# A change to a kernel

A Trainium2 kernel in raw Bass. Each change is traced through the code before it is run; then its result is given, and at the end why.

## The inputs

From the reference program:

~~~python
kernel_name = 'mk_xattn_ffn_d2_seqx_r4_72fc23'
~~~

The reference program's inputs, by name, type and shape:

~~~text
x: float32 [4, 512, 256]
ctx_1024: float32 [4, 512, 256]
L0_xattn_Wq: float32 [256, 256]
L0_xattn_bq: float32 [256]
L0_xattn_Wk: float32 [256, 256]
L0_xattn_bk: float32 [256]
L0_xattn_Wv: float32 [256, 256]
L0_xattn_bv: float32 [256]
L0_xattn_Wo: float32 [256, 256]
L0_xattn_bo: float32 [256]
L0_ffn_W_up: float32 [1024, 256]
L0_ffn_W_down: float32 [256, 1024]
L0_ffn_W_q: float32 [512, 256]
L0_ffn_keys: float32 [4, 64, 2, 64]
L0_ffn_down_embed: float32 [1024, 256]
L0_ffn_up_embed: float32 [1024, 256]
L1_xattn_Wq: float32 [256, 256]
L1_xattn_Wk: float32 [256, 256]
L1_xattn_Wv: float32 [256, 256]
L1_ffn_ln_gamma: float32 [256]
L1_ffn_ln_beta: float32 [256]
L1_ffn_gate_w: float32 [8, 256]
L1_ffn_w1: float32 [8, 512, 256]
L1_ffn_w2: float32 [8, 256, 512]
~~~

## The kernel

This version passes the check below. Parts that the changes do not touch are left out, as marked.

~~~python
from collections import Counter, namedtuple
from contextlib import ExitStack
import numpy as np
import concourse.bass as bass
from concourse import mybir
ALU = mybir.AluOpType
ACT = mybir.ActivationFunctionType
AX = mybir.AxisListType.X
F32 = mybir.dt.float32
F32R = mybir.dt.float32r
F16 = mybir.dt.float16
U32 = mybir.dt.uint32
P = 128
B, T, D = 4, 512, 256
TT, KC = T // P, D // P
H, DH = 16, 16
HG = 4
NG = H // HG
NU = NG * TT
NPAIR = H // 2
SCALE = DH ** -0.5
BIAS, UNITS = 0.1, 10
HALF = 64
BROW = 3 * DH
NB = 2 * TT
# ... lines 26 to 35 stand in the diff
NE = 1024
EC = NE // P
RH, NK, RD = 4, 64, 64
NX = NE // NK
YK = NK // 2
DELTA = 2.0 ** -22
NTL = B * TT
FRONT, YBANK = 6, 7
RING, KEEP = 3, (3, 3, 2, 3)
ME, MF = 8, 512
MC = MF // P
# ... lines 47 to 54 left out
TAB = {"expert": (0, ME), "upto": (ME, (ME - 1) * ME), "tile": (ME + (ME - 1) * ME, NTILE)}
# ... lines 56 to 59 left out
def shape_constants():
# ... lines 61 to 76 left out
    low = np.stack([(i % HALF) // DH == part for part in (1, 2)], 1).astype(np.float32)
# ... lines 78 to 80 left out
        at, n = TAB[name]
        tab[:, at:at + n] = value
    put("expert", e)
    put("upto", (e[None, :] <= e[:-1, None]).reshape(-1))
    put("tile", np.arange(NTILE))
    put("row", i[:, None])
    put("base", CAP * e)
    put("token", P * np.arange(B * TT)[None, :] + i[:, None])
    return {
        "c_tab": tab, "c_before": (i[:, None] < i[None, :]).astype(np.float16),
        "c_ident": np.eye(P, dtype=np.float32),
        "c_dist": np.abs(i[:, None] - i[None, :]).astype(np.float32),
# ... lines 93 to 99 stand in the diff
PREPARE = {**halves(-21, "k"), **halves(-17, "q"), **halves(-13, "v")}
PREPARE[-21] += (("xt", 0, None),)
PREPARE[-20] += (("xt", 1, None),)
PREPARE_SECOND = whole({-16: ("k", 0), -15: ("k", 1), -14: ("xt", 0), -13: ("xt", 1), -12: ("q", 0), -11: ("q", 1), -10: ("v", 0), -9: ("v", 1)})
FINISH = {**whole({20: ("on", 0), 21: ("on", 1)}), **halves(23, "wo")}
FINISH_2 = {**whole({20: ("on", 0), 21: ("on", 1)}), **halves(22, "wo")}
FINISH_LAST = whole({21: ("on", 0), 22: ("on", 1), 23: ("wo", 0), 24: ("wo", 1)})
ROUTE = whole({23: ("gt", 0), 24: ("gt", 1), 25: ("gl", 0), 31: ("rk", 0)})
ROUTE_LAST = whole({25: ("gt", 0), 26: ("gt", 1), 27: ("gl", 0), 31: ("rk", 0)})
# ... lines 109 to 115 stand in the diff
BUSY = {LASTU + 5: 2, LASTU + 13: 3}
STEPS = (range(-HG, LASTU + 9), range(-HG, LASTU + 18))
PREPARE_1 = whole({-18: ("k", 0), -17: ("k", 1), -14: ("xt", 0), -13: ("xt", 1), -12: ("q", 0), -11: ("q", 1), -10: ("v", 0), -9: ("v", 1)})
PREPARED = ((None, PREPARE_1, PREPARE, PREPARE), (None, PREPARE_SECOND, PREPARE, PREPARE))
STACKS = (None, 10, 12, 12)
NEXT_CTX = ((2, -9), (-HG, -9))
# ... lines 122 to 127 stand in the diff
            nonlocal n, rounded
# ... lines 129 to 144 stand in the diff
            add("first", kind, 0, i)
        for U in STEPS[L]:
            steps.setdefault(U, [])
            extra = []
            for b in range(B):
                prepare = PREPARED[L][b]
                if b and U - NU * b in prepare:
                    extra += [(kind, b, i, half) for kind, i, half in prepare[U - NU * b]]
                extra += [(kind, b, i, half) for kind, i, half in CLOSED[L][b].get(U - NU * b, ())]
            if L == 0 and U in START:
                extra.append((START[U][0], 0, START[U][1], None))
# ... lines 156 to 164 stand in the diff
            if U == -1:
                if L == 0:
                    add(U, "v", 0, 0)
                add(U, "m", 0, 0)
                if L == 0:
                    add(U, "v", 0, 1)
            if U == 2:
                add(U, "m", 0, 1)
# ... lines 173 to 179 stand in the diff
        if 0 <= s - 3 < NTL:
            order += [("at", s - 3, 0), ("at", s - 3, 1)]
        if s + 2 < NTL:
            order.append(("sim", s + 2, 0))
        if s % 2 and (s + 3) // 2 < NTL // 2:
            order.append(("xt", (s + 3) // 2, 0))
        if s in (13, 14):
            order.append(("k", 0, s - 13))
        if s == 15:
            order += [("v", 0, 0), ("v", 0, 1), ("cx", 0, 0), ("cx", 0, 1), ("q", 0, 0), ("q", 0, 1)]
        if 2 <= s + 1 < NTL:
# ... lines 191 to 208 left out
def build(nc, a, out):
    ctx = ExitStack()
    with ctx:
        sb = lambda name, shape, dt=F32: ctx.enter_context(nc.sbuf_tensor(name, shape, dt))
        sem = lambda name: ctx.enter_context(nc.semaphore(name))
# ... lines 214 to 238 left out
        negmax = sb("negmax", [P, 2, HG * TT])
        m_sb = sb("m_sb", [HG * TT, 2, P], F32R)
        rec = sb("rec", [P, TT, HG])
# ... lines 242 to 258 left out
        eb = lambda name, shape, dt=F32: early.enter_context(nc.sbuf_tensor(name, shape, dt))
        sq = eb("sq", [P, NPAIR, T], F32R)
        sk = eb("sk", [P, NPAIR, T], F32R)
# ... lines 262 to 271 left out
        with ExitStack() as first:
            wst = first.enter_context(nc.sbuf_tensor("wst", [P, 2, EW], F32R))
# ... lines 274 to 346 left out
        ff1s = [half_of(sq, i).rearrange("p (k n) -> p k n", k=KC) for i in range(2)]
        downs = [half_of(sk, i).rearrange("p (k n) -> p k n", k=KC) for i in range(2)]
        wst_hl = [wst[:, i].rearrange("p (w i n) -> p w i n", w=2, i=2) for i in range(2)]
        raw = [moe_w[:, i].rearrange("p (w n) -> p w n", w=2) for i in range(2)]
        col = lambda name: tab[:, TAB[name][0]:sum(TAB[name])]
        st_rows = pt[:, 0:2, :]
        st_dist = pt[:, 3, 0:P]
        st_wq = wst[0:RD, 1, 0:8 * D].bitcast(F32).rearrange("p (a d) -> p a d", d=D)
        st_keys = wst[0:RD, 1, 8 * D:8 * D + RH * 2 * NK].bitcast(F32)
        wret_full = wst[:, 1, 2560:2560 + KC * RH * 2 * NK].rearrange("p (k n) -> p k n", k=KC).bitcast(F32)
        bo_full = wk[1][:, 0, :]
        bv_wide = last_up[:].rearrange("p (k m) -> p k m", k=KC)
        wfirst = wst[:, 0, 0:4 * KC * P].bitcast(F32).rearrange("p (w k e n) -> p w k e n", w=2, k=KC, e=2)
        bfirst = wst[:, 0, 3072:3080].bitcast(F32).rearrange("p (w i e) -> p w i e", w=2, i=2)
        low_rows = wst[:, 0, 3080:3082].bitcast(F32)
# ... lines 362 to 368 stand in the diff
        order4 = ring_order()
        pair_of = lambda item: ps[:, 2 + 2 * (pairs[item] % 2):4 + 2 * (pairs[item] % 2), :].rearrange("p a t -> p (a t)")
        s_x = [sem(f"x_in{b}") for b in range(B)]
        s_ctx = [sem(f"ctx_in{i}") for i in range(2)]
        s_wk = sem("key_weights_in"); s_wqk = sem("query_weights_in"); s_w = sem("weights_in"); s_late = sem("late_weights_in"); s_ci = sem("consts_in")
        s_selin = sem("selector_in"); s_sel = sem("selector_ready")
        s_conv = sem("consts_ready"); s_ms = sem("memsets_done"); s_fps = sem("first_pairs_psum"); s_fpl = sem("first_pairs_high"); s_fp = sem("first_pairs_stacked"); s_fb = sem("first_pairs_bias_in"); s_wf = sem("first_weights_arranged")
        s_wrl = sem("wret_split"); s_gi = sem("gate_weights_scaled"); s_wr = sem("ret_weights_in"); s_dk = sem("first_key_rows_written"); s_rows_in = sem("row_patterns_in"); s_crow = sem("const_rows_ready"); s_crowp = sem("const_rows_ready_later"); s_one = sem("one_row_ready"); s_rowin = sem("one_rows_in")
        s_bo_bc = sem("bo_ready"); s_va0 = sem("v_pads_ready")
        s_lnv = sem("ln_var"); s_lnd = sem("ln_sd"); s_rstd = sem("ln_rstd"); s_ln = sem("ln_out"); s_ln0 = sem("ln_out_first")
        s_job = sem("job_psum"); s_jd = sem("job_emptied_dve"); s_ja = sem("job_emptied_act")
        s_hi = sem("qk_high"); s_dw = sem("rows_written"); s_ld = [sem(f"stack_in{g}") for g in range(NG)]
        s_mr = [sem(f"max_rows_in{i}") for i in range(2)]
        s_st = sem("scoresT_psum"); s_e = sem("probs_ready")
# ... lines 383 to 390 left out
        s_bh = sem("first_tiles_high"); s_v1 = sem("ln1_seed"); s_r1 = sem("ln1_rstd"); s_cn = sem("first_norm_out"); s_v2 = sem("ln2_seed"); s_r2 = sem("ln2_rstd")
# ... lines 392 to 406 left out
        x_split = lambda p: (s_jd, at[0, "nx", 0, p].done) if p < 2 else (s_xsl, p - 1)
        t_split = lambda n: (s_jd, at[0, "nt", 0, n].done) if n < 2 else (s_tl, n - 1)
        kcut = lambda w: w.rearrange("(k p) n -> p k n", p=P)
        rows_out = lambda n: 128 * n - 64
        tokens_of = lambda job: slice(0, T) if job.half is None else slice(T // 2 * job.half, T // 2 * (job.half + 1))
# ... lines 412 to 414 left out
        def _(sp):
            def load_ctx(L, b):
                if L == 0 and b >= 2:
                    sp.wait_ge(s_job, at[0, "v", b - 2, 1].n + 1)
                if L == 1 and b < 2:
                    sp.wait_ge(s_job, at[0, "v", b + 2, 1].n + 1)
                if L == 1 and b == 2:
                    sp.wait_ge(s_front, front["v", 0, 1] + 1)
                if L == 1 and b == 3:
                    sp.wait_ge(s_job, at[1, "v", 1, 1].n + 1)
                sp.dma_start(ctxT[:, b % 2], kcut(a["ctx"][b])).then_inc(s_ctx[b % 2], 16)
            def write_rows(L, b, kind, s):
# ... lines 427 to 429 left out
                else:
                    sp.wait_ge(s_jd, at[L, kind, b, s].done)
                dst = rows[L, b, j].rearrange("l p t -> p l t")
                alone, both = (0, slice(1, 3)) if kind == "k" else (2, slice(0, 2))
# ... lines 434 to 436 left out
            def load_stacks(L, b, g):
                if b:
                    sp.wait_ge(s_st, 2 * (LASTU * L + NU * (b - 1) + 4 * g + 3) + 2)
                if g == 0:
                    sp.wait_ge(s_dw, rows_out(B * L + b + 1))
                for s in range(2):
                    stack(L, b, g, s, sq)
                    stack(L, b, g, s, sk)
            def stack(L, b, g, s, dst):
                src = rows[L, b, s if dst is sq else 2 + s].rearrange("l (i e) t -> (l i) e t", e=NPAIR)
                sp.dma_start(dst[HALF * s:HALF * s + BROW, 2 * g:2 * g + 2, :].bitcast(F32), src[:, 2 * g:2 * g + 2, :]).then_inc(s_ld[g], 16)
            def load_max(L, b, g):
                n = NG * (B * L + b) + g
                sp.wait_ge(s_jd, at[L, "m", b, g].done)
                for s in range(2):
                    sp.dma_start(sq[HALF * s + MROW[L]:HALF * s + MROW[L] + 1, 2 * g:2 * g + 2, :].bitcast(F32),
                                 m_sb[8 * s:8 * s + 8, n % 2, :].bitcast(F32)).then_inc(s_mr[n % 2], 16)
            def first_rows():
# ... lines 455 to 459 left out
                for s in range(2):
                    sp.dma_start(sk[HALF * s + MROW[1]:HALF * s + MROW[1] + 1, :, :].bitcast(F32),
                                 one_row[0:1, 0, :].bitcast(F32).unsqueeze(1).broadcast_to([1, NPAIR, T])).then_inc(s_rowin, 16)
                for g in range(NG):
                    for s in range(2):
                        stack(1, 0, g, s, sk)
# ... lines 466 to 469 left out
                for g in range(NG):
                    for s in range(2):
                        stack(1, 0, g, s, sq)
            def attention(L):
                for U in STEPS[L]:
                    for b in range(B):
                        u = U - NU * b
# ... lines 477 to 479 left out
                        for kind, i, half in prepare.get(u - 1, ()) if b else ():
# ... lines 481 to 489 left out
            for s in range(2):
                sp.dma_start(st_rows[HALF * s + BROW:HALF * s + BROW + NB + 1], a["c_rows"]).then_inc(s_rows_in, 16)
# ... lines 492 to 498 left out
            for dst, src in ((st_wq, a["w_ret"].rearrange("(a n) d -> n a d", n=RD)), (st_keys, a["keys"].rearrange("n h p k -> n (h p k)"))):
# ... lines 500 to 506 left out
            for s in range(2):
                stack(0, 0, 1, s, sk)
            sp.wait_ge(s_dw, rows_out(1))
            for s in range(2):
                stack(0, 0, 1, s, sq)
            load_max(0, 0, 0)
            sp.wait_ge(s_crowp, 4)
            for g in range(2, NG):
                for s in range(2):
                    stack(0, 0, g, s, sk)
                    stack(0, 0, g, s, sq)
# ... lines 518 to 528 left out
            sp.wait_ge(s_st, 4 * LASTU)
            sp.wait_ge(s_pv, 2 * LASTU)
# ... lines 531 to 552 left out
        def _(pool):
# ... lines 554 to 576 left out
            def wret_low(k):
                pool.wait_ge(s_ja, at[0, "wr", 0, k].done)
                pool.tensor_tensor(wret[:, 1, k, :], wret_full[:, k, :], wret[:, 0, k, :].bitcast(F32), ALU.subtract).then_inc(s_wrl, 1)
            def bias_out():
                pool.wait_ge(s_ja, at[0, "gb", 0, 0].done)
                pool.tensor_tensor(bo_bc[:], bo_full, bo_bc[:], ALU.add).then_inc(s_bo_bc, 1)
            def norm(L, b, blocks=range(TT)):
# ... lines 584 to 587 left out
                else:
                    pool.wait_ge(s_job, at[L, "xt", b - 1, 1].n + 1)
# ... lines 590 to 601 left out
            for pairs_of in (slice(2, 4), slice(4, NPAIR)):
                for i, dst in enumerate((sk, sq)):
# ... lines 604 to 640 left out
            def near_bias(U):
                c = U % TT
                for half in range(2):
                    pool.wait_ge(s_e, 2 * U + half + 1)
# ... lines 645 to 658 left out
            for U in range(LASTU):
# ... lines 660 to 783 left out
            for U in STEPS[1]:
                if U >= 6 and U % 4 == 2 and U - 6 < LASTU - 4:
                    b, g = divmod((U - 6) // 4, NG)
                    cols = slice(64 * g, 64 * g + 64)
                    pool.wait_ge(s_jd, at[1, "ot", b, g].done)
# ... lines 789 to 791 left out
                if U in (7, 23):
                    norm(1, 2 + (U - 7) // NU)
                b, part = divmod(U - 21, NU)
# ... lines 795 to 797 left out
                b, part = divmod(U - 33, NU)
# ... lines 799 to 807 left out
                if U in range(41, 57, 2):
                    if U == 41:
                        pool.wait_ge(s_job, at[1, "v", B - 1, 1].n + 1)
# ... lines 811 to 820 left out
        def _(act):
# ... lines 822 to 825 left out
            def empty(L, job):
                act.wait_ge(s_job, job.n + 1)
                src = ps[:, job.bank, :]
                if job.kind == "xt":
                    act.copy(xnT[:, job.i, :], src).then_inc(s_ja, 1)
                if job.kind == "on":
                    if L == 0 and job.b == B - 1 and job.i == 0:
                        act.wait_ge(s_top, 2)
                    act.copy(xnT[:, job.i, :], src).then_inc(s_ja, 1)
                if job.kind == "nx":
                    if job.i == 0:
                        act.wait_ge(s_dw, rows_out(B))
                    act.copy(xst[job.i][:, 0].rearrange("p k t -> p (k t)"), src).then_inc(s_bh, 1)
                if job.kind == "nt":
                    act.copy(turned[job.i][:, 0], src).then_inc(s_bh, 1)
                if job.kind == "gt":
                    act.copy(xnT3[:, job.i, :], src).then_inc(s_ja, 1)
                if job.kind == "wr":
                    act.copy(wret[:, 0, job.i, :], src)
                    act.copy(wret_full[:, job.i, :], src).then_inc(s_ja, 1)
                if job.kind == "gb":
                    act.copy(bo_full, src[:, 0:D])
                    act.copy(gbc[:], src[:, D:D + 2 * ME].rearrange("p (i e) -> p i e", i=2)).then_inc(s_ja, 1)
                if job.kind == "v":
# ... lines 850 to 854 left out
                    ins.then_inc(s_ja, 1)
# ... lines 856 to 870 left out
            def attention(L):
                if L == 0:
                    first_pairs("k")
                for job in table[L]["first"]:
                    if job.kind == "k" and job.i == 0:
                        act.wait_ge(s_ci, 16 * NCI)
                        act.activation(near[:], st_dist, ACT.Exp, scale=-BIAS).then_inc(s_nr, 1)
# ... lines 878 to 880 left out
                for U in STEPS[L]:
                    Ug = LASTU * L + U
# ... lines 883 to 887 left out
                    if L == 0 and U == LASTU:
# ... lines 889 to 891 left out
                    if U >= 5 and U % 4 == 1 and U - 5 < LASTU:
                        n = (Ug - 5) // 4
                        act.wait_ge(s_pv, 4 * n + 4)
                        if U > 5:
                            act.wait_ge(s_job, at[L, "ot", (U - 9) // NU, (U - 9) % NU // 4].n + 1)
                        act.copy(oT[:], ps[:, OBANK, :]).then_inc(s_oT, 1)
                    if L == 0 and U == LASTU + 1:
# ... lines 899 to 906 left out
                    if L == 0 and U in (3, 4):
                        cols = slice(NX * YK * (U - 3), NX * YK * (U - 2))
                        act.wait_ge(s_selin, 16)
                        act.copy(sel[:, cols], st_sel[:, cols]).then_inc(s_sel, 1)
                    if L == 0 and U == 24:
                        act.copy(one_row[0:1, 0, :].rearrange("p (a t) -> p a t", t=P), ones[0:1, :].unsqueeze(1).broadcast_to([1, T // P, P])).then_inc(s_one, 1)
                    if L == 1 and U >= 30 and U % NU == 14 and U < 30 + LASTU:
                        act.wait_ge(s_gm, (U - 30) // NU + 1)
                        act.activation(ee[:], lg2[:], ACT.Exp).then_inc(s_ge, 1)
                    for half in range(2):
                        if 0 <= U < LASTU:
# ... lines 918 to 925 stand in the diff
                                    empty(L, job)
            def first_pairs(kind):
                which = int(kind == "k")
                act.wait_ge(s_fb, 16 * 2)
                if kind == "q":
                    act.wait_ge(s_conv, 3)
                for e in range(2):
                    n = 2 * (1 - which) + e
                    act.wait_ge(s_fps, n + 1)
                    act.activation(first_high[:, n, :], ps[:, 2 + n, :], ACT.Identity, bias=bfirst[:, which, 1, e:e + 1],
                                   scale=low_rows[:, which:which + 1]).then_inc(s_fpl, 1)
            def first_query_rows(s):
                act.wait_ge(s_jd, at[0, "q", 0, s].done)
# ... lines 939 to 945 left out
            for i, dst in enumerate((sk, sq)):
# ... lines 947 to 956 left out
            def sim_copy(n):
                act.wait_ge(*(s_job, at[0, "nt", 0, n - 2].n + 1) if n < 4 else (s_front, front["T", n - 2, 0] + 1))
# ... lines 959 to 964 left out
            def expand(n, h):
# ... lines 966 to 973 left out
                act.activation(weight(n, h), pair_of(("S", n, h)), ACT.Exp, bias=negm[:, n % RING, h:h + 1]).then_inc(s_pe, 1)
            def small_exp(n):
                act.activation(ex[:, n % RING], ex[:, n % RING], ACT.Exp).then_inc(s_small, 1)
# ... lines 977 to 981 left out
            def weight_silu(n, h):
# ... lines 983 to 985 left out
                act.activation(weight(n, h), weight(n, h), ACT.Silu, scale=rz[:, n % RING, h:h + 1]).then_inc(s_w4, 1)
            def clamped_silu(n):
                act.wait_ge(s_cl, n + 1)
                flat = e64[:, n % RING].rearrange("p h i j -> p (h i j)")
                act.activation(flat, flat, ACT.Silu, scale=hdc[:, n % RING:n % RING + 1], accum_out=wc[:, n:n + 1]).then_inc(s_wc, 1)
# ... lines 991 to 1064 left out
            def scale(j):
# ... lines 1066 to 1069 left out
                act.activation(yo[:, j % 3, :], ps[:, 6 + j % 2, 0:D], ACT.Copy, scale=wsel[:, j:j + 1]).then_inc(s_y, 1)
            act.wait_ge(s_tile, 1)
            tile_hi(0)
            for j in range(NTILE):
                gelu(j)
                if j + 1 < NTILE:
                    tile_hi(j + 1)
                if j >= 1:
                    scale(j - 1)
                gelu_hi(j)
            scale(NTILE - 1)
# ... lines 1081 to 1092 stand in the diff
                return ins
            def extra(L, job, part):
                b, i = job.b, job.i
                dst = ps[:, job.bank, :]
                if part == 0:
                    bank_free(job)
                if job.kind in ("xt", "on", "gt") and part == 0:
                    src = {"xt": xn, "on": on, "gt": x_tok[:, b]}[job.kind]
                    if job.kind == "on":
                        pe.wait_ge(s_jd, at[L, "ot", b, NG - 1].done)
                    for t in range(TT):
                        if job.kind == "xt" and i == 0:
                            pe.wait_ge(s_ln if b else s_ln0, TT * ((B - 1) * L + b - 1 if b else L) + t + 1)
                        if job.kind == "gt" and i == 0 and t == 0:
                            pe.wait_ge(s_res, NG * (b + 1))
                        ins = pe.transpose(dst[:, t * P:(t + 1) * P], src[:, t, i * P:(i + 1) * P], ident[:])
                    ins.then_inc(s_job, 1)
                if job.kind == "gl" and part == 0:
                    pe.wait_ge(s_ja, at[1, "gt", b, 1].done)
# ... lines 1112 to 1115 left out
                    ins.then_inc(s_job, 1)
                if job.kind == "wr" and part == 0:
# ... lines 1118 to 1123 left out
                    ins.then_inc(s_job, 1)
                if job.kind == "gb" and part == 0:
# ... lines 1126 to 1131 left out
                    ins.then_inc(s_job, 1)
                if job.kind == "nx" and part == 0:
# ... lines 1134 to 1137 left out
                    ins.then_inc(s_job, 1)
                if job.kind == "ns" and part == 0:
                    pe.wait_ge(s_wrl, KC)
                    pe.wait_ge(s_jd, at[0, "nx", 0, 0].done)
                    for k in range(KC):
                        ins = products(dst, lambda j: xst[0][:, j, k, i * P:(i + 1) * P], lambda j: wret[:, j, k, :], k == 0, k == KC - 1)
                    ins.then_inc(s_job, 1)
                if job.kind == "nt" and part == 0:
                    pe.wait_ge(s_jd, at[0, "ns", 0, i].done)
                    for h in range(RH):
                        ins = pe.transpose(dst[:, h * P:(h + 1) * P], simcat[i][:, 2 * NK * h:2 * NK * (h + 1)], ident[:])
                    ins.then_inc(s_job, 1)
                if job.kind == "rk" and part == 0:
# ... lines 1151 to 1155 left out
                    ins.then_inc(s_job, 1)
                if job.kind in "kq":
# ... lines 1158 to 1160 left out
                    if part == 0 and job.kind == "q":
                        pe.wait_ge(s_ja, at[L, "xt", b, 1].done)
                    tok = tokens_of(job)
                    ins = pe.matmul(dst[:, tok], w[L][:, part, i * P:(i + 1) * P], src[:, part, tok], start=(part == 0), stop=(part == 1))
                    if part:
                        ins.then_inc(s_job, 1)
                if job.kind in ("v", "wo"):
                    w, src = (wv[L], ctxT[:, b % 2]) if job.kind == "v" else (wo, xnT)
                    if job.kind == "wo" and part == 0:
                        pe.wait_ge(s_ja, at[L, "on", b, 1].done)
                    t = 2 * i + part
                    if job.half in (None, part):
                        for k in range(KC):
                            ins = pe.matmul(dst[:, part * D:(part + 1) * D], src[:, k, t * P:(t + 1) * P], w[:, k, :], start=(k == 0), stop=(k == KC - 1))
                        if part or job.half is not None:
# ... lines 1176 to 1202 stand in the diff
                g, c = divmod(u, TT)
                Ug = LASTU * L + U
                if L == 0:
                    pe.wait_ge(s_near, 2 * U + 1)
                else:
                    pe.wait_ge(s_e, 2 * Ug + 2)
                if u == 0 and (b or L == 0):
                    pe.wait_ge(s_ja, at[L, "v", b, 1].done)
                if c == 0 and Ug:
                    pe.wait_ge(s_oT, Ug // 4)
                for j in range(HG):
                    if L == 0 and j == 2:
                        pe.wait_ge(s_near, 2 * U + 2)
                    ins = pe.matmul(ps[32 * j:32 * j + 32, OBANK, :], v_aug[:, b % 2, c, HG * g + j, :],
                                    pt[:, 4 * (U % 2) + j, :], start=(c == 0), stop=(c == TT - 1))
                ins.then_inc(s_pv, 1)
            def turn_out(L, job):
                bank_free(job)
                pe.wait_ge(s_oT, NG * (B * L + job.b) + job.i + 1)
                for t in range(TT):
                    ins = pe.transpose(ps[:, job.bank, t * P:(t + 1) * P], oT[:, t * P:(t + 1) * P], ident[:])
                ins.then_inc(s_job, 1)
            def keep_busy(count):
                for i in range(count):
# ... lines 1227 to 1233 stand in the diff
                which, src = (1, ctxT[:, 0]) if kind == "k" else (0, xnT)
                for e in range(2):
                    for k in range(KC):
                        ins = pe.matmul(ps[:, 2 + 2 * (kind == "q") + e, :], wfirst[:, which, k, e, :], src[:, k, :], start=(k == 0), stop=(k == KC - 1))
                    ins.then_inc(s_fps, 1)
            def attention(L):
                if L == 0:
                    pe.wait_ge(s_ms, 3)
                    keep_busy(6)
                    pe.wait_ge(s_wk, 16 * 2)
# ... lines 1244 to 1250 left out
                    first_pairs("k")
                    pe.wait_ge(s_ci, 16 * NCI)
                for job in table[L]["first"]:
                    if job.kind == "k" and job.i == 1:
                        pe.wait_ge(s_conv, 2)
                        pe.wait_ge(s_wqk, 16 * 3)
                        pe.wait_ge(s_ja, at[0, "xt", 0, 1].done)
                        first_pairs("q")
                    for part in range(2):
                        extra(L, job, part)
# ... lines 1261 to 1304 stand in the diff
                    for job in around[0:1]:
                        for part in range(2):
                            extra(L, job, part)
                    if 1 <= U <= LASTU:
                        values(L, U - 1)
                    for job in jobs:
                        if job.kind == "ot":
                            turn_out(L, job)
                        if job.kind == "m":
                            turn_max(L, job)
                    if L and U == -1:
                        finish_tile(NTL - 1)
                    for job in around[1:2]:
                        for part in range(2):
                            extra(L, job, part)
# ... lines 1320 to 1343 left out
            def similarity(n):
                front_free(("sim", n, 0))
                pe.wait_ge(*x_split(n // 2))
                tok = slice((n % 2) * P, (n % 2 + 1) * P)
# ... lines 1348 to 1356 left out
            def hidden(n):
# ... lines 1358 to 1361 left out
                tok = slice((n % 2) * P, (n % 2 + 1) * P)
# ... lines 1363 to 1445 left out
            for s in range(NTL):
# ... lines 1447 to 1461 left out
                if s == 0:
                    pe.wait_ge(s_jd, at[0, "wo", B - 1, 1].done)
# ... lines 1464 to 1528 left out
            for j in range(NTILE):
# ... lines 1530 to 1533 left out
                if j:
                    down(j - 1, before)
                turn_gelu(j)
                before, w0 = w0, w1
            down(NTILE - 1, before)
        @block.vector
        def _(dve):
# ... lines 1541 to 1562 left out
            def inverse_root(dst, var):
                own_wait(root_seed(dst, var, root[:, 0, 0:dst.shape[-1]]))
                for i in range(NEWTON):
                    if i:
                        own_wait(ins)
                    ins = root_round(dst)
                return ins
            def empty(L, job):
                dve.wait_ge(s_job, job.n + 1)
                src = ps[:, job.bank, :]
                b, i = job.b, job.i
# ... lines 1574 to 1581 stand in the diff
                    tok = tokens_of(job)
                    dve.wait_ge(s_hi, job.turn)
# ... lines 1584 to 1596 stand in the diff
                    if n >= 2:
                        dve.wait_ge(s_mr[n % 2], 32 * (n // 2))
                    dve.tensor_copy(m_sb[:, n % 2, :], src[0:HG * TT, 0:P]).then_inc(s_jd, 1)
                if job.kind == "ot":
                    o4 = src.rearrange("p (t j c) -> p t j c", t=TT, j=HG)
                    if b or i:
                        dve.wait_ge(s_jd, at[L, "ot", (NG * b + i - 1) // NG, (i - 1) % NG].done)
                    own(dve.reciprocal(rec[:], o4[:, :, :, DH]))
                    own.wait()
                    if L == 1 and b:
                        dve.wait_ge(s_res, NG * (b - 1) + i + 1)
                    dve.tensor_tensor(on[:, :, 64 * i:64 * (i + 1)].rearrange("p t (j c) -> p t j c", c=DH), o4[:, :, :, 0:DH],
                                      rec[:].unsqueeze(3).broadcast_to([P, TT, HG, DH]), ALU.mult).then_inc(s_jd, 1)
                    if (L, b, i) == (1, B - 1, NG - 1):
                        cols = slice(64 * i, 64 * i + 64)
                        dve.wait_ge(s_jd, job.done)
# ... lines 1613 to 1617 left out
                if job.kind == "wo":
# ... lines 1619 to 1621 left out
                    dve.tensor_tensor(dst, src[:, tokens_of(job)], dst, ALU.add).then_inc(s_jd, 1)
            def attention(L):
# ... lines 1624 to 1627 left out
                for job in table[L]["first"]:
                    if job.kind == "k" and job.i == 1:
                        first_pairs("q")
                    if job.by == "d":
                        empty(L, job)
                for U in STEPS[L]:
                    for job in table[L][U]:
                        if job.by == "d":
# ... lines 1636 to 1646 left out
                    b, part = divmod(U - 27, NU)
                    if L == 0 and 0 <= b < 3 and part in (0, 1):
                        if part == 0:
                            dve.wait_ge(s_jd, at[0, "wo", b, 1].done)
# ... lines 1651 to 1661 left out
                    if L == 0 and U == LASTU:
                        root_seed(rstd1[:, TT:3 * TT], mv1[:, TT:3 * TT, 1], root[:, 0, 0:2 * TT]).then_inc(s_v1, 1)
                    if L == 0 and U == LASTU + 1:
                        dve.wait_ge(s_wh, 1)
                        dve.tensor_tensor(downs[1], wdown_e[:], downs[0].bitcast(F32), ALU.subtract).then_inc(s_wl, 1)
                    if L == 0 and U == LASTU + 4:
# ... lines 1668 to 1676 left out
                    b, part = divmod(U - 19, NU)
                    if L == 1 and 0 <= b < B:
                        if part in (0, 1):
                            dve.wait_ge(s_res, NG * (b + 1))
# ... lines 1681 to 1695 left out
            def first_pairs(kind):
# ... lines 1697 to 1701 left out
                for e in range(2):
                    n = 2 * (1 - which) + e
                    dve.wait_ge(s_fpl, n + 1)
                    for s in range(2):
                        r = slice(HALF * s, HALF * s + BROW)
                        dve.scalar_tensor_tensor(out=(sk if which else sq)[r, e, :], in0=ps[r, 2 + n, :], scalar=bfirst[r, which, 0, e:e + 1],
                                                 in1=first_high[r, n, :].bitcast(F32), op0=ALU.add, op1=ALU.subtract).then_inc(s_fp, 1)
            def norm1_first(p):
                dve.wait_ge(s_job, at[0, "xt", B - 1, 1].n + 1)
                dve.wait_ge(s_jd, at[0, "wo", 0, 1].done)
                for t in range(2 * p, 2 * p + 2):
                    dve.tensor_scalar(xnb_first[p][:, t % 2, :], x_tok[:, 0, t, :], mv1[:, t, 0:1], rstd1[:, t:t + 1], ALU.subtract, ALU.mult).then_inc(s_n1, 1)
            def top8(n):
# ... lines 1715 to 1717 left out
                dve.wait_ge(*(s_jd, at[0, "ns", 0, n].done) if n < 2 else (s_fe, front["sim", n, 0] + 1))
# ... lines 1719 to 1725 left out
                own(dve.tensor_reduce(mag[:], sxy[:, r].rearrange("p h s j -> p h (s j)"), AX, ALU.add, apply_absolute_value=True))
# ... lines 1727 to 1773 left out
            def gate_logits(job, src):
# ... lines 1775 to 1778 left out
                dve.tensor_tensor(lg[:], src[:, :, 0:ME], lg2[:], ALU.subtract).then_inc(s_jd, 1)
                dve.wait_ge(s_jd, job.done)
# ... lines 1781 to 1793 left out
            def gate_pick(b):
                own.wait()
                for i in range(2):
                    own(dve.tensor_tensor(pick[:, i], per_e(col("expert")), per_t(two_e[:, i, :]), ALU.is_equal))
# ... lines 1798 to 1800 left out
                own(dve.tensor_copy(pay[:, b % 2, :, D + ME], col("token")[:, TT * b:TT * (b + 1)]))
                own.wait()
                dve.tensor_tensor(pick16[:], pick[:, 0], pick[:, 1], ALU.add).then_inc(s_pick, 1)
            def gate_weights(b):
                dve.wait_ge(s_ge, b + 1)
                own_wait(dve.tensor_reduce(gz[:], ee[:], AX, ALU.add))
# ... lines 1807 to 1810 left out
            def place_tokens(job, src):
                b = job.b
                src = src[:, 0:(TT + 1) * ME].rearrange("p (t e) -> p t e", e=ME)
                count = col("base") if b == 0 else base[:]
                own_wait(dve.tensor_tensor(place[:], src[:, 0:TT], count.unsqueeze(1).broadcast_to([P, TT, ME]), ALU.add))
                dve.tensor_tensor(base[:], src[:, TT], count, ALU.add).then_inc(s_jd, 1)
            def place_rows(b):
                own_wait(dve.tensor_tensor(pick_row[:], pick[:], place[:].unsqueeze(1).broadcast_to([P, 2, TT, ME]), ALU.mult))
                own_wait(dve.tensor_reduce(rowf[:], pick_row[:], AX, ALU.add))
                own_wait(dve.tensor_copy(rowi[:, b], rowf[:]))
                dve.sem_inc(s_rows, 1)
            def tile_tables():
                per_tile = lambda v, n: v.unsqueeze(1).broadcast_to([P, NTILE, n])
                per_e = lambda v, n: v.unsqueeze(2).broadcast_to([P, NTILE, n])
                dve.wait_ge(s_jd, at[1, "rk", B - 1, 0].done)
                own_wait(dve.tensor_tensor(cnt[:], base[:], col("base"), ALU.subtract))
# ... lines 1827 to 1830 left out
                own_wait(dve.tensor_tensor(upto[:], col("upto").rearrange("p (c e) -> p c e", e=ME), tiles[:].unsqueeze(1).broadcast_to([P, ME - 1, ME]), ALU.mult))
                own_wait(dve.tensor_reduce(cum[:], upto[:], AX, ALU.add))
                own_wait(dve.tensor_tensor(past[:], per_e(col("tile"), ME - 1), per_tile(cum[:], ME - 1), ALU.is_ge))
                own_wait(dve.tensor_reduce(tile_e[:], past[:], AX, ALU.add))
                own_wait(dve.tensor_tensor(past[:], past[:], per_tile(tiles[:, 0:ME - 1], ME - 1), ALU.mult))
                own_wait(dve.tensor_reduce(tile_s[:], past[:], AX, ALU.add))
                own(dve.tensor_tensor(is_e[:], per_tile(col("expert"), ME), per_e(tile_e[:], ME), ALU.is_equal))
                own_wait(dve.tensor_tensor(tile_s[:], col("tile"), tile_s[:], ALU.subtract))
# ... lines 1839 to 1844 left out
                own_wait(dve.tensor_reduce(tile_n[:], past8, AX, ALU.add))
                own_wait(dve.scalar_tensor_tensor(out=skip[:], in0=tile_s[:], scalar=col("row"), in1=tile_n[:], op0=ALU.add, op1=ALU.is_ge))
# ... lines 1847 to 1858 left out
            dve.tensor_scalar(wq[0][:], wq[0][:], SCALE * UNITS, None, ALU.mult).then_inc(s_conv, 1)
            dve.wait_ge(s_conv, 1)
            first_weights(0)
            dve.tensor_scalar(bqk[:, 0, :], bqk[:, 0, :], SCALE * UNITS, None, ALU.mult).then_inc(s_conv, 1)
            dve.wait_ge(s_fb, 16 * 2)
            dve.tensor_scalar(bfirst[:, 0], bfirst[:, 0], SCALE * UNITS, None, ALU.mult).then_inc(s_conv, 1)
# ... lines 1865 to 1889 left out
            def norms8(n):
                r = n % RING
                dve.wait_ge(s_small, n + 1)
                own(dve.tensor_reduce(zz[:], ex[:, r, 2 * RH:3 * RH, :], AX, ALU.add))
# ... lines 1894 to 1928 left out
            dve.wait_ge(s_jd, at[0, "wo", B - 1, 1].done)
# ... lines 1930 to 1985 left out
            def tile_dest(j):
# ... lines 1987 to 1993 left out
                own_wait(dve.tensor_reduce(wsel[:, j:j + 1], mix[:], AX, ALU.add))
# ... lines 1995 to 2006 left out
def layout(i):
# ... lines 2008 to 2013 left out
    for which, (name, low) in enumerate((("q", 1), ("k", 2))):
        for e in range(2):
            for s in range(2):
                head = f(f"L0_xattn_b{name}")[(2 * e + s) * DH:(2 * e + s + 1) * DH]
                for part in range(3):
                    at_row = HALF * s + DH * part
# ... lines 2020 to 2022 left out
    return {
# ... lines 2024 to 2027 left out
        "w_ret": c(f("L0_ffn_W_q")), "keys": c(f("L0_ffn_keys").transpose(3, 0, 2, 1)),
# ... lines 2029 to 2044 left out
~~~

## The check

Each version is built for the chip and then run in the instruction-level simulator with its race detector on. The run must end, and the outputs must be finite and agree with the reference within bounds. A version can fail by a data race, a semaphore race, a deadlock, NaN or inf, wrong values, a read of memory that it has not written, or a refusal by the build. The simulator fills memory that was never written with NaN and refuses most reads of bytes that still belong to an earlier tile. The race detector takes semaphore waits and drains, with what follows from them, as order. Queue order serves between TensorE's matmuls and transposes, except in the row-tile case below; on another engine it does not order a compute instruction's write after an earlier compute instruction's read, whatever the distance. It also counts as data races, when nothing orders them, two engines on one PSUM bank and 32-partition quadrant, reads included; two matmuls from different row tiles of one tiling mode into one bank and quadrant; and two Pool instructions in which different Q7 cores both read or both write the same 16 partitions, the cores being counted from each operand's start partition. A wait on an engine's compute instruction covers its earlier compute instructions. Most reads of SBUF or PSUM bytes last written under another tensor's name are refused, padding included.

## Change 1, to the kernel above

~~~diff
--- before.py
+++ after.py
@@ -26,10 +26,10 @@
 MROW = (BROW + NB, BROW)
 LEAD = 7
 LASTU = B * NU
-JBANK = (0, 1, 7)
-AHEAD = (0, 1, 7, 2, 3, 4)
-EARLY = (0, 1, 3, 2, 4, 5)
+JBANK = 7
+NPAIRS = 3
 LAST = (7, 6)
+FIRST_BANKS = (0, 1, 7)
 OBANK = 6
 FF = 1024
 FC = FF // P
@@ -93,7 +93,7 @@
         "c_rows": rows, "c_low": low,
         "c_sel": sel.reshape(2 * NK, -1),
     }
-Job = namedtuple("Job", "n kind b i by done bank after half turn")
+Job = namedtuple("Job", "n kind b i by done bank after half turn banks")
 EMPTIED_BY_ACT = ("xt", "v", "on", "gt", "wr", "gb")
 halves = lambda at, kind: {at + 2 * i + h: ((kind, i, h),) for i in range(2) for h in range(2)}
 whole = lambda steps: {at: (job + (None,),) for at, job in steps.items()}
@@ -109,7 +109,7 @@
 CLOSED = ((FINISH, FINISH, FINISH_2, FINISH_LAST), (ROUTE, ROUTE, ROUTE, ROUTE_LAST))
 FIRST = (("xt", 0), ("xt", 1), ("k", 0), ("k", 1), ("q", 0))
 START = {-3: ("q", 1), 8: ("wr", 0), 9: ("wr", 1), 13: ("gb", 0)}
-MORE = {0: 6, 1: 6, 2: 6, 3: 5, 4: 5, 5: 5, 6: 5, 7: 5, 8: 5}
+MORE = {0: 6, 1: 6, 2: 6, 3: 6, 5: 6, 7: 6}
 AHEAD_B = {57: ("nx", 0), 58: ("ns", 0), 59: ("ns", 1), 60: ("nt", 0), 61: ("nt", 1), 62: ("nx", 1)}
 SPLIT_OUT = (8, 15, 20, 27, 32, 39, 44, 51)
 LOAD_RAW = (15, 16, 22, 28, 34, 40)
@@ -122,6 +122,13 @@
 def attention_jobs():
     n, count, table, at, turn, last = 0, {"a": 0, "d": 0}, [], {}, Counter(), {}
     rounded = 0
+    keys = {}
+    def occupy(banks):
+        return tuple({id(last[bank]): last[bank] for bank in banks if bank in last}.values())
+    def next_pair():
+        turn["pair"] += 1
+        first = 2 * ((turn["pair"] - 1) % NPAIRS)
+        return (first, first + 1)
     for L in range(2):
         steps = {}
         def add(U, kind, b, i, half=None):
@@ -129,16 +136,31 @@
             rounded += kind in "kq"
             by = "a" if kind in EMPTIED_BY_ACT else "d"
             count[by] += 1
-            if L == 0 and U != "first" and U > LASTU:
-                banks = LAST
+            if U == "first":
+                banks = (FIRST_BANKS[turn[U] % len(FIRST_BANKS)],)
+                turn[U] += 1
+            elif L == 0 and U > LASTU:
+                banks = (LAST[turn["last"] % len(LAST)],)
+                turn["last"] += 1
+            elif kind == "s":
+                banks = next_pair()
+            elif kind == "ot" or (kind, i, U) == ("v", 1, -1) or L and U < 0 or any(job.banks == (JBANK,) for job in steps[U] if job.kind != kind != "m"):
+                banks = next_pair()[0:1]
             else:
-                banks = AHEAD if L == 0 and U != "first" and U < 0 else EARLY if L and U < 0 else JBANK
-            bank = banks[turn[banks] % len(banks)]
-            turn[banks] += 1
-            job = Job(n, kind, b, i, by, count[by], bank, last.get(bank), half, rounded)
-            at[L, kind, b, i] = last[bank] = job
+                banks = (JBANK,)
+            job = Job(n, kind, b, i, by, count[by], banks[0], occupy(banks), half, rounded, banks)
+            at[L, kind, b, i] = job
+            for bank in banks:
+                last[bank] = job
             steps.setdefault(U, []).append(job)
             n += 1
+        def add_keys(U, half):
+            banks = next_pair()
+            done = 2 * (LASTU * L + U) + half + 1
+            job = Job(-1, "key", U, half, "e", done, banks[0], occupy(banks), None, 0, banks)
+            keys[L, U, half] = job
+            for bank in banks:
+                last[bank] = job
         steps["first"] = []
         scored = 0
         for kind, i in FIRST if L == 0 else ():
@@ -156,9 +178,15 @@
             if L == 0 and U in AHEAD_B:
                 extra.append((AHEAD_B[U][0], 0, AHEAD_B[U][1], None))
             more = MORE.get(U, 4)
-            scores = [("s", n // (4 * NU), n % (4 * NU), None) for n in range(scored, min(scored + more, 4 * LASTU))]
+            scores = [("s", n // (4 * NU), n % (4 * NU), None) for n in range(scored, min(scored + more, 4 * LASTU), 2)]
             scored += more
-            for kind, b, i, half in scores[:2] + extra + scores[2:]:
+            if 0 <= U < LASTU:
+                add_keys(U, 0)
+            for kind, b, i, half in scores[:1] + extra:
+                add(U, kind, b, i, half)
+            if 0 <= U < LASTU:
+                add_keys(U, 1)
+            for kind, b, i, half in scores[1:]:
                 add(U, kind, b, i, half)
             if U >= 6 and U % 4 == 2 and U - 6 < LASTU:
                 add(U, "ot", (U - 6) // NU, (U - 6) % NU // 4)
@@ -173,7 +201,7 @@
             if U % 4 == 1 and 1 < U < LASTU - 3:
                 add(U, "m", (U + 3) // NU, (U + 3) % NU // 4)
         table.append(steps)
-    return table, at, n, count
+    return table, at, n, count, keys
 def front_order():
     order = []
     for s in range(NTL + 3):
@@ -362,7 +390,7 @@
         first_high = wst[:, 0, 1024:1024 + 4 * T].rearrange("p (n t) -> p n t", n=4)
         st_sel = wst[:, 0, 0:2 * NX * YK].bitcast(F32)
         ps = ctx.enter_context(nc.psum_tensor("ps", [P, 8, 512], F32))
-        table, at, jobs, emptied = attention_jobs()
+        table, at, jobs, emptied, keys = attention_jobs()
         front = {item: n for n, item in enumerate(front_order())}
         order6 = front_order()
         pairs = {item: n for n, item in enumerate(ring_order())}
@@ -918,8 +946,9 @@
                             if half == 0 and U >= 2:
                                 act.wait_ge(s_pv, Ug - 1)
                             act.wait_ge(s_st, 2 * Ug + half + 1)
+                            bank = keys[L, U, half].bank
                             act.activation(pt[:, 4 * (U % 2) + 2 * half:4 * (U % 2) + 2 * half + 2, :],
-                                           ps[:, 2 + 2 * half:4 + 2 * half, :], ACT.Exp, scale=(BIAS, SCALE)[L]).then_inc(s_e, 1)
+                                           ps[:, bank:bank + 2, :], ACT.Exp, scale=(BIAS, SCALE)[L]).then_inc(s_e, 1)
                         if half == 0:
                             for job in table[L][U]:
                                 if job.kind in ("xt", "k", "q", "v", "on", "gt", "wr", "gb", "nx", "nt"):
@@ -1081,12 +1110,12 @@
         @block.tensor
         def _(pe):
             def emptied_by(job):
-                pe.wait_ge({"a": s_ja, "d": s_jd}[job.by], job.done)
+                pe.wait_ge({"a": s_ja, "d": s_jd, "e": s_e}[job.by], job.done)
             def bank_free(job):
-                if job.after:
-                    emptied_by(job.after)
-            def last_ahead(L, bank):
-                return max(job for U in STEPS[L] if U < 0 for job in table[L][U] if job.bank == bank)
+                for before in job.after:
+                    emptied_by(before)
+            def last_in(L, bank, U):
+                return max((job for u in range(-HG, U) for job in table[L][u] if bank in job.banks))
             def products(dst, lhs, rhs, first, last):
                 for i, j in ((0, 0), (0, 1), (1, 0)):
                     ins = pe.matmul(dst, lhs(i), rhs(j), start=(first and i == j == 0), stop=(last and i == 1))
@@ -1176,27 +1205,29 @@
                             ins.then_inc(s_job, 1)
             def score(L, job):
                 v, i = divmod(job.i, 4)
-                pair, t, s = v // 2, 2 * (v % 2) + i // 2, i % 2
+                pair, t = v // 2, 2 * (v % 2) + i // 2
                 if v % 4 == 0 and i == 0:
                     if L == 0 and job.b == 0 and v == 0:
                         pe.wait_ge(s_fp, 8)
                     else:
                         pe.wait_ge(s_ld[v // 4], 64 * (B * L + job.b + (v > 0)))
                 bank_free(job)
-                r = slice(HALF * s, HALF * s + MROW[L])
-                pe.matmul(ps[:, job.bank, :], sq[r, pair, t * P:(t + 1) * P], sk[r, pair, :], start=True, stop=True).then_inc(s_job, 1)
+                for s in range(2):
+                    r = slice(HALF * s, HALF * s + MROW[L])
+                    ins = pe.matmul(ps[:, job.bank + s, :], sq[r, pair, t * P:(t + 1) * P], sk[r, pair, :], start=True, stop=True)
+                ins.then_inc(s_job, 1)
             def scores_by_key(L, U, half):
                 b, u = divmod(U, NU)
                 g, c = divmod(u, TT)
                 n = NG * (B * L + b) + g
                 if c == 0 and half == 0:
                     pe.wait_ge(s_mr[n % 2], 32 * (n // 2 + 1))
-                if U:
-                    pe.wait_ge(s_e, 2 * (LASTU * L + U - 1) + half + 1)
+                key = keys[L, U, half]
+                bank_free(key)
                 pair = 2 * g + half
                 for s in range(2):
                     r = slice(HALF * s, HALF * s + MROW[L] + 1)
-                    ins = pe.matmul(ps[:, 2 + 2 * half + s, :], sk[r, pair, c * P:(c + 1) * P], sq[r, pair, :], start=True, stop=True)
+                    ins = pe.matmul(ps[:, key.bank + s, :], sk[r, pair, c * P:(c + 1) * P], sq[r, pair, :], start=True, stop=True)
                 ins.then_inc(s_st, 1)
             def values(L, U):
                 b, u = divmod(U, NU)
@@ -1227,7 +1258,7 @@
                     pe.matmul(ps[:, 5, :].rearrange("p (a t) -> p a t", t=P), ones[:], ones[:].unsqueeze(1).broadcast_to([P, 512 // P, P]), start=True, stop=True)
             def turn_max(L, job):
                 bank_free(job)
-                pe.wait_ge(s_jd, at[L, "s", job.b, 16 * job.i + 15].done)
+                pe.wait_ge(s_jd, at[L, "s", job.b, 16 * job.i + 14].done)
                 n = NG * (B * L + job.b) + job.i
                 pe.transpose(ps[0:HG * TT, job.bank, 0:P], negmax[:, n % 2, :], ident[:]).then_inc(s_job, 1)
             def first_pairs(kind):
@@ -1261,44 +1292,38 @@
                 if L:
                     pe.wait_ge(s_rowin, 16 * 2)
                 for U in STEPS[L]:
-                    if L and U == 0:
-                        for bank in EARLY[2:]:
-                            emptied_by(last_ahead(1, bank))
                     if L and U in BUSY:
                         keep_busy(BUSY[U])
                     if L == 0 and U == LASTU + 1:
                         pe.wait_ge(s_e, 2 * LASTU)
+                        for bank in range(2, 6):
+                            emptied_by(last_in(0, bank, LASTU + 1))
                         pe.wait_ge(s_sel, 2)
                         logits(0, 0)
                         logits(0, 1)
                     if L == 0 and U == LASTU + 4:
                         for bank in (0, 1):
-                            emptied_by(max(job for job in at.values() if job.n < at[0, "ot", B - 1, NG - 1].n and job.bank == bank))
+                            emptied_by(last_in(0, bank, LASTU + 1))
                         hidden(0)
                         logits(0, 2)
                         logits(0, 3)
-                    if L == 0 and U == 0:
-                        for bank in AHEAD[3:]:
-                            emptied_by(last_ahead(0, bank))
                     jobs = table[L][U]
                     around = [job for job in jobs if L == 0 and U == -1 and job.kind == "v"]
                     scores = [job for job in jobs if job.kind == "s"]
                     extras = [job for job in jobs if job not in around and job.kind in ("xt", "k", "q", "v", "on", "wo", "gt", "gl", "rk", "wr", "gb", "nx", "ns", "nt")]
-                    keys = 0 <= U < LASTU
-                    if keys:
+                    by_key = 0 <= U < LASTU
+                    if by_key:
                         scores_by_key(L, U, 0)
                     if L and U == 0:
                         pe.wait_ge(s_x2, NTL // 2)
                     for job in scores[0:1]:
                         score(L, job)
-                    for job in scores[1:2]:
-                        score(L, job)
                     for job in extras:
                         extra(L, job, 0)
                         extra(L, job, 1)
-                    if keys:
+                    if by_key:
                         scores_by_key(L, U, 1)
-                    for job in scores[2:]:
+                    for job in scores[1:]:
                         score(L, job)
                     if L and U < 0:
                         finish_part(NTL - 2, U + HG)
@@ -1574,8 +1599,8 @@
                 if job.kind == "s":
                     v, r = divmod(i, 4)
                     n = NG * (B * L + b) + v // 4
-                    col = 8 * (r % 2) + 4 * (v // 2 % 2) + 2 * (v % 2) + r // 2
-                    dve.tensor_reduce(negmax[:, n % 2, col:col + 1], src, AX, ALU.max, negate=True).then_inc(s_jd, 1)
+                    col = 4 * (v // 2 % 2) + 2 * (v % 2) + r // 2
+                    dve.tensor_reduce(negmax[:, n % 2, col:col + 9:8], ps[:, job.bank:job.bank + 2, :], AX, ALU.max, negate=True).then_inc(s_jd, 1)
                 if job.kind in ("k", "q"):
                     which = int(job.kind == "k")
                     j = 2 * which + i
@@ -1584,13 +1609,13 @@
                     dve.scalar_tensor_tensor(out=hl[:, j, 1, tok], in0=src[:, tok], scalar=0.0 if L else bqk[:, which, i:i + 1], in1=hl[:, j, 0, tok].bitcast(F32),
                                              op0=ALU.max if L else ALU.add, op1=ALU.subtract).then_inc(s_jd, 1)
                 if job.kind == "nx":
-                    dve.wait_ge(s_bh, i + 1)
+                    dve.wait_ge(s_bh, (1, 4)[i])
                     dve.tensor_tensor(xst[i][:, 1].rearrange("p k t -> p (k t)"), src,
                                       xst[i][:, 0].rearrange("p k t -> p (k t)").bitcast(F32), ALU.subtract).then_inc(s_jd, 1)
                 if job.kind == "ns":
                     dve.tensor_copy(simcat[i], src).then_inc(s_jd, 1)
                 if job.kind == "nt":
-                    dve.wait_ge(s_bh, 2 + i + 1)
+                    dve.wait_ge(s_bh, 2 + i)
                     dve.tensor_tensor(turned[i][:, 1], src, turned[i][:, 0].bitcast(F32), ALU.subtract).then_inc(s_jd, 1)
                 if job.kind == "m":
                     n = NG * (B * L + b) + i
~~~

### Trace

1. Hunks in order.
 - Constants: `JBANK` becomes bank 7, `NPAIRS = 3` gives pairs (0,1), (2,3), (4,5), and `FIRST_BANKS` is added. `AHEAD` and `EARLY` go.
 - `Job` gains `banks`; `after` becomes a tuple.
 - `MORE` has new counts.
 - `attention_jobs`: `occupy`, `next_pair`, `add_keys`, a new bank choice, and scores in steps of 2.
 - `keys` is returned and unpacked.
 - ACT's Exp reads the key's pair.
 - PE: `emptied_by` learns `s_e`, `bank_free` loops, and `last_in` replaces `last_ahead`.
 - `score` issues two matmuls with one increment; `scores_by_key` uses its pair.
 - `turn_max` waits on score 16i+14.
 - The attention loop loses its U == 0 waits for the `EARLY` and `AHEAD` banks.
 - DVE: a two-bank `tensor_reduce`, and new `s_bh` values for nx and nt.

2. Score count. `MORE` adds 2 at six steps, 12 in all; the old table added 3·2 + 6·1 = 12. Every value is even, so `scored` stays even and `range(..., 2)` yields even indices. Totals: 16 after U=-1, then 22, 28, 34, 40, 44, 50, 54, 60, 64 after U=8. m for group 1 comes at U=2 (needs 32, has 34), group 2 at U=5 (48, has 50), group 3 at U=9 (64, has 68). The last score falls at U=56. The key `at[L,"s",b,16*i+14]` is even and exists.

3. Columns. For r in {0, 2}, `col = 4*(v//2 % 2) + 2*(v % 2) + r//2` is at most 7. `col:col+9:8` names col and col+8, at most 15 of 16. The input [P,2,512] reduced over X gives [P,2]. The old column put s at offset 8·s, so row tile s in bank+s lands in the same column. DVE may read PSUM, and only one input comes from there.

4. Row tiles in one bank. `score` and `scores_by_key` write s=0 to the even bank and s=1 to the odd one. Could the next user of a bank collide? It runs `bank_free` over `occupy(banks)`, which collects the last user of each bank. The Trainium skill's PSUM page forbids different row tiles in one bank × quadrant at once; here they take two banks and each reuse waits for the reader. The increment sits on the second matmul, and the TensorE page says matmuls complete in program order.

5. Does allocation order equal PE issue order? Allocated at U: key0, first score, extras, key1, other scores, ot, then v0, m, v1 at U=-1. PE issues `scores_by_key(L, U, 0)`, `scores[0:1]`, extras, key1, `scores[1:]`, around[0], values, ot/m, around[1]. They agree, so each `after` names an earlier instruction.

6. Waits on keys. `done = 2*(LASTU*L+U)+half+1` matches ACT's Exp order on `s_e`. Trip at U=10 with pairs p: key0 p, s p+1, key1 p+2, second s p, ot p+1. The second score waits for Exp half 0 of U=10. That Exp needs `s_pv >= Ug-1`, so values 8, issued at U=9. No cycle arises there. With an extra in a pair (U=20, v in 7 and on in p+2), key1 takes p and waits for Exp half 0, which ACT runs before its empties. ACT's half 1 comes after those empties, whose PE jobs precede key1. This closes.

7. Bank 7 as a single bank. m at U=5 follows q1 of b=1 in bank 7 and waits for its DVE emptying; DVE reaches q1 and the scores before m in table order. The next extra then waits for m, whose copy waits `s_mr` for n-2. For n=2 that is `load_max` of group 0, already waited for by key U=0. At U=-1, k1 holds 7, v0 and v1 take pairs, and m takes 7. No circle.

8. Start of L=0. first jobs take 0, 1, 7, 0, 1. The first score takes (0,1), waiting for k1 and q0. The next takes (2,3), which `first_pairs` used; `s_fp >= 8` covers both kinds' DVE reads and, through `s_fpl`, ACT's. `keep_busy(6)` on bank 5 is earlier on the same queue.

9. Does `keep_busy` at L=1 hit bank 5, which has no wait? ot and diverted extras take `next_pair()[0:1]`, an even bank. Bank 5 holds only scores and keys. values(63) waited for the last Exp at U=64, and the last scores were waited for by turn_max. At U=69 nothing reads bank 5.

10. Hand-off to the front phase. At U=65 PE waits `s_e >= 128` and `last_in` for banks 2 to 5 up to U=64; earlier users were waited for by the chain. Banks 0 and 1 follow at U=68. All six banks have jobs, so `max` is not empty, and n is unique inside `table`. Jobs beyond 64 take 7, 6 alternately: ot in 7, on0 in 6 after ot's emptying, hence after the last `oT` copy.

11. Start of L=1. Pair turns in L=0: 128 scores, 128 keys, 15 ot, v1, and 11 diverted extras (U=-1, 11, 12, 13, 20, 21, 27, 28, 36, 37, 57), 283 in all. So the first scores take (2,3), (4,5), then (0,1). Previously 0, 1, 3, 2 were taken at U=-4 and 4, 5 at U=-3. Could an `expand` of the last tile still read 4 or 5? The waits that retire the front's banks are in lines left out; nothing printed shows one missing. Jobs at U<0 avoid bank 7, and at U=0 the `s_x2` wait precedes k0 in bank 7.

12. `s_bh`. Table order is nx0 at 57, nt0 at 60, nt1 at 61, nx1 at 62, so ACT's counts are 1, 2, 3, 4. DVE now waits nx (1, 4) and nt (2, 3), each naming exactly its own copy. Without the value 4, nx1 would have met only nt0's count, since nt1 no longer waits for 4.

13. Names. `keys` inside PE's loop became `by_key`, so the closure's dict is not shadowed. `steps[U]` exists before the bank test. `id`-keyed `occupy` handles a job in both banks.

14. Weighing. Every printed bank reuse has a wait, the counts match, and no cycle was found. The riskiest access is the score in (4,5) at U=-4 of L=1, whose guard is in lines left out. The riskiest printed one is key1 reusing key0's pair, closed by `bank_free(key)` on `s_e`. The forecast is a pass.

Verdict before the run: it passes the check (chance of passing: 73 in 100).

### Result

The version passed the check. It also gave the right result on a Trainium2 chip.

## Why change 1 passed

A near version deadlocked:

~~~text
DeadlockException: Deadlock detected!
simulate(): machine quiescent with 26 timeline(s) still parked — deadlock:
  core 0 I-14715: parked on SemWait { wait: SyncWait { sync_type: semaphore, id: 182, ant_name: Some("first_tiles_high"), wait_mode: sem_ge_imm, wait_value: Some(3), wait_reg: None }, receive_overhead_ns: 7 }
  core 0 I-1526: parked on SemWait { wait: SyncWait { sync_type: semaphore, id: 148, ant_name: Some("probs_ready"), wait_mode: sem_ge_imm, wait_value: Some(124), wait_reg: None }, receive_overhead_ns: 35 }
[cut]
~~~

From that version to this one:

~~~diff
--- before.py
+++ after.py
@@ -1610,5 +1610,5 @@
                                              op0=ALU.max if L else ALU.add, op1=ALU.subtract).then_inc(s_jd, 1)
                 if job.kind == "nx":
-                    dve.wait_ge(s_bh, i + 1)
+                    dve.wait_ge(s_bh, (1, 4)[i])
                     dve.tensor_tensor(xst[i][:, 1].rearrange("p k t -> p (k t)"), src,
                                       xst[i][:, 0].rearrange("p k t -> p (k t)").bitcast(F32), ALU.subtract).then_inc(s_jd, 1)
@@ -1616,5 +1616,5 @@
                     dve.tensor_copy(simcat[i], src).then_inc(s_jd, 1)
                 if job.kind == "nt":
-                    dve.wait_ge(s_bh, 2 + i + 1)
+                    dve.wait_ge(s_bh, 2 + i)
                     dve.tensor_tensor(turned[i][:, 1], src, turned[i][:, 0].bitcast(F32), ALU.subtract).then_inc(s_jd, 1)
                 if job.kind == "m":
~~~

The tightest place is the emptying of `("nt", 0)` and `("nt", 1)`. Both now take bank 7, at U=60 and U=61, with nothing between them there. `bank_free` for nt1 therefore waits on DVE's `s_jd` for nt0.

ACT raises `s_bh` in table order: nx0 1, nt0 2, nt1 3, nx1 4. With `2 + i + 1`, DVE's nt0 waited for 3, which is ACT's copy of nt1. That copy needs PE's nt1, and PE's nt1 needs bank 7 emptied by DVE's nt0: a cycle.

The message shows "first_tiles_high" parked at 3. It also shows "probs_ready" parked at 124, the Exp of U=61, half 1, which ACT issues after emptying nt1. The message does not name who waits there.

`2 + i` asks only for nt0's own copy, so the cycle is gone. `(1, 4)[i]` then becomes necessary: nx1's old value 2 was covered by nt1's earlier wait for 4, which is now 3.

In the kernel before the change the old values passed because `JBANK` rotated over `(0, 1, 7)`, so nt1 did not reuse nt0's bank. The deciding rule comes from the code: a wait must not need work queued behind the waiter's own release.

The trace in hindsight. The forecast was right. Step 12 decided it: it counted `s_bh` as 1, 2, 3, 4 and saw why nx1 needs 4. It did not see that the old 3 for nt0 would close a cycle through bank 7.

Step 6 is false in "v in 7 and on in p+2". At U=20 the loop over b adds on (b=0) before v (b=2), so on takes bank 7 and v the pair; key1 still follows key0's pair.

Step 11 left banks 4 and 5 at U=-4 of L=1 to left-out lines. Its 283 pair turns recount. The simulator run and the chip run showed no fault there.

To carry over. When jobs that rotated over several PSUM banks are moved onto one bank, recount each shared-semaphore wait against the increment order: a value one too high, harmless before, can require the next job in the same bank.
